# A change to a kernel

A Trainium2 kernel in raw Bass. Each change is traced through the code before it is run; then its result is given, and at the end why.

## The inputs

From the reference program:

~~~python
kernel_name = 'mk_conv_seq_d4_conv_nchw16_r4_045031'
~~~

The reference program's inputs, by name, type and shape:

~~~text
x: float32 [16, 16, 32, 32]
L0_conv_pn_g: float32 [1024]
L0_conv_pn_b: float32 [1024]
L0_conv_Wqk_p: float32 [1024, 2048]
L0_conv_Wv_p: float32 [1024, 1024]
L0_conv_conv_p_w: float32 [128, 1, 3, 3]
L0_conv_conv_p_b: float32 [128]
L0_conv_Wout_p: float32 [1024, 1024]
L0_conv_pln_g: float32 [1024]
L0_conv_pln_b: float32 [1024]
L0_conv_Wqk_w: float32 [1024, 2048]
L0_conv_wn_g: float32 [16384]
L0_conv_wn_b: float32 [16384]
L0_conv_Wv_w: float32 [16384, 1024]
L0_conv_conv_w_w: float32 [128, 1, 3, 3]
L0_conv_conv_w_b: float32 [128]
L0_conv_Wout_w: float32 [1024, 16384]
L1_conv_w1: float32 [16, 16, 3, 3]
L1_conv_b1: float32 [16]
L1_conv_w2: float32 [16, 16, 3, 3]
L1_conv_b2: float32 [16]
L2_conv_w1: float32 [16, 16, 3, 3]
L2_conv_b1: float32 [16]
L2_conv_w2: float32 [16, 16, 3, 3]
L2_conv_b2: float32 [16]
L3_conv_alpha_param: float32 []
L3_conv_beta_param: float32 []
~~~

## The kernel

This version passes the check below. Parts that the changes do not touch are left out, as marked.

~~~python
from contextlib import ExitStack
import concourse.bass as bass
from concourse import mybir
F32 = mybir.dt.float32
FR = mybir.dt.float32r
ALU = mybir.AluOpType
ACT = mybir.ActivationFunctionType
AX = mybir.AxisListType
P = 128
B, C, S = 16, 16, 32
HEADS = 8
PS = 8
PPW = S // PS
TOK = B * PPW * PPW
PD = PS * PS * C
WD = S * S * C
DH = PD // HEADS
KC = PD // P
TT = TOK // P
NBLK = TT * HEADS
BL = B // TT
G = 4
RG = S // G
WP = S + 2
ROWF = WP * B
ROW = S * B
NSLOT = 4
SLOTF = KC * 1024
PREFIX = ["q", "V0", "V1", "k", "V2", "V3", "V4", "v", "V5", "V6", "V7", "wq", "wk", "o"]
NV = WD // P // KC
NO = WD // 1024
V_FIRST = 8
STEPS = 10
NCH = 4
CC = C // NCH
HALF = ROW // 2
SLOTS = STEPS * NCH
LOOP_FROM = NCH + 3
LOOPS = (SLOTS + 1 - LOOP_FROM) // NCH
LOOP_END = LOOP_FROM + NCH * LOOPS
LN_EPS, D_EPS, DT = 1e-5, 1e-6, 0.01
LN2 = 0.6931471805599453
NCONV = 4
WB = 8
WAVES = S // WB
NPIECE = 4
QUAD = 32
def columns(w, layer):
    return (0 if w == 0 else WB * w - 1 - layer), (S if w == WAVES - 1 else WB * (w + 1) - 1 - layer)
def convs_after(s):
    if s == NO - 1:
        return [(WAVES - 1, layer) for layer in range(NCONV)]
    return [(w, s - G + 1 - G * w) for w in range(WAVES - 1) if 0 <= s - G + 1 - G * w < NCONV]
def halo_rows(eng, copy, shifts, w, layer, source, waits, halo_sem):
    a_, b_ = columns(w, layer)
    src, halo = source
    at = slice(a_ * B, b_ * B)
    cols = lambda part, g0, g1, dw: src[part, g0:g1, a_ + dw:b_ + dw, :].rearrange("p g w b -> p g (w b)")
    for semaphore, count in waits:
        eng.wait_ge(semaphore, count)
    for dw in shifts:
        copy(halo[dw * QUAD:(dw + 1) * QUAD, 1:G, at], cols(slice(P - QUAD, P), 0, G - 1, dw)).then_inc(halo_sem, 1)
    for n, dw in enumerate(shifts):
        eng.wait_ge(halo_sem, (w * NCONV + layer) * 2 * len(shifts) + n + 1)
        copy(halo[dw * QUAD:dw * QUAD + C, 0:G - 1, at], cols(slice(0, C), 1, G, dw)).then_inc(halo_sem, 1)
def pairs_done(w, layer, h):
    return (w * NCONV // 2 + layer // 2) * 2 + h + 1
PARAMS = [("pn_g", KC), ("pn_b", KC), ("pln_g", KC), ("pln_b", KC), ("wn_g", P), ("wn_b", P),
# ... lines 69 to 74 left out
NPARAM = _at
UX = ((1, "SV"), (-1, "-SV"))
UY = ((0, "2DV"), (1, "DV"), (-1, "DV"))
UXY = ((2, "DS"), (1, "2DS"), (-1, "-2DS"), (-2, "-DS"))
UYY = ((0, "6DD"), (1, "4DD"), (-1, "4DD"), (2, "DD"), (-2, "DD"))
UXX = ((0, "-2SS"), (2, "SS"), (-2, "SS"))
MATS = ["SV", "-SV", "DV", "2DV", "SS", "-2SS", "DS", "2DS", "-2DS", "-DS", "DD", "4DD", "6DD"]
NF = (S - 2) * B
EDGE_BANK = (3, 4, 0, 1)
NVM = 2 * len(MATS) * P
def build(nc, x_patch, x_window, x_conv, params, wqk_p, wv_p, wout_p, wqk_w, wv_w, wout_w,
          conv_band, conv_halo, vmats, edge, out):
    with ExitStack() as ctx:
        def sb(name, cols):
            return ctx.enter_context(nc.sbuf_tensor(name, [P, cols], F32))
        def sem(name):
            return ctx.enter_context(nc.semaphore(name))
        with ExitStack() as shared:
            vmr = shared.enter_context(nc.sbuf_tensor("vmr", [P, NVM], FR))
            u_parts = shared.enter_context(nc.sbuf_tensor("u_parts", [P, 2 * NCH * ROWF], FR))
        ring = sb("ring", NSLOT * SLOTF)
        prm = sb("prm", NPARAM)
        ones = sb("ones", P)
        xw = sb("xw", P * B + B)
        xa = sb("xa", G * ROWF)
        reg_a = sb("reg_a", 2048)
        reg_b = sb("reg_b", 2048)
        reg_c = sb("reg_c", 2048)
        reg_d = sb("reg_d", G * ROWF)
        reg_e = sb("reg_e", 2048)
        reg_f = sb("reg_f", 2048)
        reg_g = sb("reg_g", 2048)
        small = sb("small", 896)
        bank = ctx.enter_context(nc.psum_tensor("bank", [P, 8, 512], F32))
        def par(name):
            a, b = COL[name]
            return prm[:, a:b]
        ident = par("ident")
        pick = par("mask")
        slot = [ring[:, r * SLOTF:(r + 1) * SLOTF].rearrange("p (k n) -> p k n", k=KC) for r in range(NSLOT)]
        fl = reg_a[:, :].rearrange("p (k t) -> p k t", k=KC)
        prob = reg_a[:, :].rearrange("p (i k) -> p i k", i=NBLK)
        sq = reg_b[:, :].rearrange("p (k t) -> p k t", k=KC)
# ... lines 118 to 123 left out
        wsq = reg_g[:, :].rearrange("p (k b) -> p k b", b=B)
        pf_t = reg_g[:, :].rearrange("p (i t) -> p i t", i=NBLK)
        xwk = xw[:, 0:P * B].rearrange("p (k b) -> p k b", b=B)
# ... lines 127 to 129 left out
        def sm(cols):
            at[0] += cols
            return small[:, at[0] - cols:at[0]]
        rstd_p, patch_part, patch_part2 = (reg_c[:, n * TOK:(n + 1) * TOK] for n in range(1, 4))
        wsum, wsq_sum, wrstd, pl_sum, pl_sq_sum, pl_rstd = (sm(B) for _ in range(6))
        pl = sm(KC * B)
        pl_sq = reg_f[:, 0:KC * B]
        pln = sm(KC * 2 * B)
        negmax, psum_exp, pinv = sm(NBLK), sm(NBLK), sm(NBLK)
        logit, lmax, wexp, wwt, omd, fct, line, ds, nds = (sm(2) for _ in range(9))
        eps_ln = sm(1)
# ... lines 141 to 143 left out
        ld_patch, ld_prm, ld_win, ld_img = sem("ld_patch"), sem("ld_prm"), sem("ld_win"), sem("ld_img")
        ld_slot = [sem(f"ld_slot{r}") for r in range(NSLOT)]
        ld_band, ld_vm = sem("ld_band"), sem("ld_vm")
        pe = {n: sem("pe_" + n) for n in (
            "slot_used", "patch_mean", "patch_var", "win_mean", "pool", "win_var", "pl_mean", "pl_var", "qkv",
            "scores", "vt", "pt", "attn", "out", "ds", "conv", "fld1", "fld2", "edge", "chunk")}
        ve = {n: sem("ve_" + n) for n in (
            "order", "consts", "patch_part", "patch_centred", "fl", "win_sums", "win_centred", "win_sq_sums", "xw", "pl_sums",
            "pl_sq_sums", "pln", "negmax", "prob", "pf", "dsl", "stage", "conv", "bank_turn", "img",
            "clip1", "clip2", "num", "slope", "outer", "cross", "kh", "diff", "clipd", "u", "scales", "fin", "halo", "u_in")}
        ac = {n: sem("ac_" + n) for n in (
            "order", "patch_sq", "patch_std", "fl", "win_sq", "win_std", "pl_std", "qkv", "vt", "exp", "pt", "rows",
            "wwk", "wv", "conv", "p2", "sqr", "lnw", "psq", "w15", "lnd", "inv", "low_end", "ends", "x3", "pad", "hi", "halo", "u_in")}
        po = {n: sem("po_" + n) for n in ("zero", "stat", "bandz", "pick", "vm", "padz", "lo", "cxy", "m", "absum", "hn")}
        ld_last, st_out = [sem(f"ld_last{n}") for n in range(NPIECE)], sem("st_out")
        block = ctx.enter_context(nc.Block())
        stat = reg_e
        STATF = KC * B + B
        stat_v = [reg_e[:, 1024 + m * STATF:1024 + (m + 1) * STATF] for m in range(4)]
        CB = (RG + 2) * C
        bands = reg_c[:, 0:3 * NCONV * CB].rearrange("p (m n) -> p m n", n=CB)
        hmats = xw[:, 0:2 * NCONV * P].rearrange("p (m n) -> p m n", n=P)
        halo_of = {0: reg_e[:, :].rearrange("p (g n) -> p g n", g=G), 1: reg_f[:, :].rearrange("p (g n) -> p g n", g=G)}
        def halo_source(layer):
            return (xa4, halo_of[0]) if layer % 2 == 0 else (xb4, halo_of[1])
        def halo_waits(w, layer):
            if layer == 0:
                return [(ve["stage"], G * (w + 1)), (po["zero"], 4)]
            before = ve if layer % 2 == 0 else ac
            return [(before["conv"], pairs_done(w, layer - 1, 1))]
        la = [NVM + 2 * NCH * ROWF]
        def arena(cols):
            la[0] += cols
            return ring[:, la[0] - cols:la[0]]
# ... lines 178 to 186 left out
        vm = ring[:, la[0]:la[0] + NVM]
        fld = dual(5 * NF)
        p2, cxy, mxy, slope = dual(NF), dual(NF), dual(NF), dual(NF)
# ... lines 190 to 196 left out
        def bank_set(q):
            return 5 - 5 * q
        def fields_in(q, n, m=1):
            return bank[:, bank_set(q) + n:bank_set(q) + n + m, 0:NF]
        def mat(name, first):
            n = MATS.index(name) + (0 if first else len(MATS))
            return vmr[:, n * P:(n + 1) * P]
        def slot_ready(eng, k):
            eng.wait_ge(ld_slot[k % NSLOT], 16 * (k // NSLOT + 1))
        k0 = len(PREFIX)
        k1 = k0 + NV - V_FIRST
        U_PREFIX = V_FIRST + 2
        U_V = U_PREFIX + NV - V_FIRST
        U_ALL = U_V + NO
        released, n_v = [], 0
        for kind in PREFIX:
            if kind in ("q", "k", "v"):
                released.append((pe["qkv"], 4 * (("q", "k", "v").index(kind) + 1)))
            elif kind == "o":
                released.append((pe["out"], 4))
            else:
                n_v += 1
                released.append((pe["slot_used"], n_v))
        @block.sync
        def _(sp):
            sp.dma_start(reg_a[:, :], x_patch).then_inc(ld_patch, 16)
            sp.dma_start(xw[:, 0:P * B], x_window).then_inc(ld_win, 16)
            vslot = 0
            for k, kind in enumerate(PREFIX + ["V"] * NSLOT):
                if k >= NSLOT:
                    sp.wait_ge(*released[k - NSLOT])
                if kind in ("q", "k"):
                    n0 = 0 if kind == "q" else PD
                    src = wqk_p.rearrange("(p k) n -> p k n", k=KC)[:, :, n0:n0 + PD]
                elif kind == "v":
                    src = wv_p.rearrange("(p k) n -> p k n", k=KC)
                elif kind == "o":
                    src = wout_p.rearrange("(h d) n -> d h n", d=DH)
                elif kind in ("wq", "wk"):
                    src = wqk_w[("wq", "wk").index(kind)].rearrange("p (k n) -> p k n", k=KC)
                else:
                    src = wv_w[vslot].rearrange("p (k n) -> p k n", k=KC)
                    vslot += 1
                sp.dma_start(slot[k % NSLOT], src).then_inc(ld_slot[k % NSLOT], 16)
            with sp.Fori(1, (NV - V_FIRST) // NSLOT) as i:
                for m in range(NSLOT):
                    sp.wait_ge(pe["slot_used"], i * NSLOT + (U_PREFIX + m - NSLOT + 1))
                    r = (k0 + m) % NSLOT
                    sp.dma_start(ring[:, r * SLOTF:(r + 1) * SLOTF], wv_w[i * NSLOT + (V_FIRST + m)]).then_inc(ld_slot[r], 16)
            with sp.Fori(0, NO // NSLOT - 1) as i:
                for m in range(NSLOT):
                    sp.wait_ge(pe["slot_used"], i * NSLOT + (U_V + m - NSLOT + 1))
                    r = (k1 + m) % NSLOT
                    sp.dma_start(ring[:, r * SLOTF:(r + 1) * SLOTF], wout_w[i * NSLOT + m]).then_inc(ld_slot[r], 16)
            for s_ in range(NO - NSLOT, NO):
                sp.wait_ge(pe["slot_used"], U_V + s_ - NSLOT + 1)
                r = (k1 + s_) % NSLOT
                if s_ < NO - 1:
                    sp.dma_start(ring[:, r * SLOTF:(r + 1) * SLOTF], wout_w[s_]).then_inc(ld_slot[r], 16)
            for n in range(NPIECE):
                sp.dma_start(ring[:, r * SLOTF + n * SLOTF // NPIECE:r * SLOTF + (n + 1) * SLOTF // NPIECE],
                             wout_w[NO - 1, :, n * SLOTF // NPIECE:(n + 1) * SLOTF // NPIECE]).then_inc(ld_last[n], 16)
            sp.wait_ge(pe["slot_used"], U_ALL)
            sp.dma_start(vm, vmats).then_inc(ld_vm, 16)
            sp.dma_start(edge_m, edge).then_inc(ld_vm, 16)
            for x in range(NCH):
                sp.wait_ge(ve["fin"], x + 1)
                sp.dma_start(out[x * P:(x + 1) * P, :], x3[:, x, :]).then_inc(st_out, 16)
            sp.wait_ge(st_out, 16 * NCH)
        @block.tensor
        def _(te):
            def used(ins):
                ins.then_inc(pe["slot_used"], 1)
            def all_sum(dst, src, ready, value, signal):
                te.wait_ge(ready, value)
                te.matmul(dst, ones[:, :], src, start=True, stop=True).then_inc(pe[signal], 1)
            def project_t(k, first, between=None):
                slot_ready(te, k)
                for h in range(HEADS):
                    if h == HEADS // 2 and between:
                        between()
                    n = first + h // 2
                    if h % 2 == 0 and n >= 2:
                        te.wait_ge(ac["qkv"], n - 1)
                    for c in range(KC):
                        if first == 0 and h == 0:
                            te.wait_ge(ac["fl"], c + 1)
                        ins = te.matmul(bank[:, 4 + n % 2, (h % 2) * TOK:(h % 2 + 1) * TOK],
                                        slot[k % NSLOT][:, c, h * DH:(h + 1) * DH], fl[:, c, :],
                                        start=(c == 0), stop=(c == KC - 1))
                    if h % 2 == 1:
                        ins.then_inc(pe["qkv"], 1)
            def thin(k, lhs, b_, n0, start, stop, pieces=False):
                for c in range(KC):
                    if pieces and c % (KC // NPIECE) == 0:
                        te.wait_ge(ld_last[c // (KC // NPIECE)], 16)
                    for j in range(4):
                        ins = te.matmul(bank[32 * j:32 * j + 32, b_, n0:n0 + 256], lhs(c),
                                        slot[k % NSLOT][:, c, 256 * j:256 * j + 256],
                                        start=start and c == 0, stop=stop and c == KC - 1, skip_group_check=True)
                return ins
            def v_slot(s):
                k = PREFIX.index(f"V{s}")
                slot_ready(te, k)
                used(thin(k, lambda c: xw[:, (s * KC + c) * B:(s * KC + c) * B + 2 * B], 7, 0, s == 0, False))
            te.wait_ge(ve["consts"], 1)
            te.wait_ge(ld_prm, 16)
            all_sum(bank[:, 0, 0:TOK], patch_part, ve["patch_part"], 1, "patch_mean")
            all_sum(bank[:, 2, 0:B], wsum, ve["win_sums"], 1, "win_mean")
            te.wait_ge(ve["win_sums"], 2)
            te.matmul(bank[:, 3, :], par("pool"), reg_g[:, 0:512], start=True, stop=True).then_inc(pe["pool"], 1)
            all_sum(bank[:, 1, 0:TOK], patch_part2, ve["patch_part"], 2, "patch_var")
            def window_sums():
                te.wait_ge(ve["patch_centred"], 1)
                all_sum(bank[:, 0, 0:B], wsq_sum, ve["win_sq_sums"], 1, "win_var")
                all_sum(bank[:, 1, 0:B], pl_sum, ve["pl_sums"], 1, "pl_mean")
            project_t(PREFIX.index("q"), 0, window_sums)
            te.wait_ge(ve["xw"], 1)
            v_slot(0)
            v_slot(1)
            all_sum(bank[:, 2, 0:B], pl_sq_sum, ve["pl_sq_sums"], 1, "pl_var")
            project_t(PREFIX.index("k"), 4)
            for n in range(2, 5):
                v_slot(n)
# ... lines 321 to 326 left out
                    ins = te.matmul(bank[:, 4 + n % 2, :], fl[:, c, t * P:(t + 1) * P],
                                    slot[kv % NSLOT][:, c, half * 512:(half + 1) * 512], start=(c == 0), stop=(c == KC - 1))
                ins.then_inc(pe["qkv"], 1)
            te.wait_ge(ac["pl_std"], 1)
            te.wait_ge(ve["pln"], 1)
            te.wait_ge(ac["qkv"], 8)
            for i in range(NBLK):
                t, h = i // HEADS, i % HEADS
# ... lines 335 to 358 left out
            for i in range(NBLK):
# ... lines 360 to 363 left out
                                prob_t[:, i, :], start=True, stop=True, skip_group_check=True)
                if i % 4 == 3:
                    ins.then_inc(pe["attn"], 1)
            for k, n0 in ((PREFIX.index("wq"), 0), (PREFIX.index("wk"), 256)):
                slot_ready(te, k)
                used(thin(k, lambda c: pln[:, c * 2 * B:(c + 1) * 2 * B], 6, n0, True, True))
            ko = PREFIX.index("o")
            slot_ready(te, ko)
            te.wait_ge(ve["pf"], 4)
# ... lines 373 to 380 left out
            te.wait_ge(ve["dsl"], 2)
            te.matmul(bank[:, 3, 0:64], reg_b[:, 0:P], ident.rearrange("p (g b) -> p g b", g=G)[:, :, 0:B],
                      start=True, stop=True).then_inc(pe["ds"], 1)
            with te.Fori(0, (NV - V_FIRST) // NSLOT) as i:
                for m in range(NSLOT):
                    te.wait_ge(ld_slot[(k0 + m) % NSLOT], i * 16 + 16 * ((k0 + m) // NSLOT + 1))
                    te.wait_ge(po["stat"], i * NSLOT + (m + 1))
                    used(thin(k0 + m, lambda c: stat_v[m][:, c * B:(c + 2) * B], 7, 0, False, False))
            def conv(w, layer):
                a_, b_ = columns(w, layer)
                src, halo = halo_source(layer)
                out_ = lambda g: bank[:, g, 0:(b_ - a_) * B]
                for g in range(G):
                    if layer % 2:
                        te.wait_ge(ac["conv"], pairs_done(w, layer - 1, g // 2))
                    elif layer:
                        te.wait_ge(ve["conv"], pairs_done(w, layer - 1, g // 2))
                    elif w:
                        te.wait_ge(ve["conv"], pairs_done(w - 1, NCONV - 1, g // 2))
                    for dw in range(3):
                        te.matmul(out_(g), bands[:, layer * 3 + dw, C:C + P],
                                  src[:, g, a_ + dw:b_ + dw, :], start=(dw == 0), stop=False)
                te.wait_ge(ac["halo"], 2 * (w * NCONV + layer + 1))
                te.wait_ge(ve["halo"], 4 * (w * NCONV + layer + 1))
                for g in range(G):
                    te.matmul(out_(g), hmats[0:6 * C, layer + (NCONV if g == G - 1 else 0), :], halo[0:6 * C, g, a_ * B:b_ * B],
                              start=False, stop=True).then_inc(pe["conv"], 1)
            def chunk_rows(x, g, half):
                w0 = half * S // 2
                return te.matmul(bank[QUAD * g:QUAD * (g + 1), 4 + x, (1 - half) * HALF:(2 - half) * HALF],
                                 pick[:, x * QUAD:(x + 1) * QUAD],
                                 xa4[:, g, 1 + w0:1 + w0 + S // 2, :], start=True, stop=True, skip_group_check=True)
# ... lines 413 to 440 left out
            def stencil(dst, part, first, terms, high):
                p3 = part.rearrange("p (w b) -> p w b", b=B)
                for n, (off, m) in enumerate(terms):
                    last = te.matmul(dst[:, 0:NF], mat(m, first), p3[:, 2 + off:S + off, :],
                                     start=(high and n == 0), stop=(not high and n == len(terms) - 1))
                return last
# ... lines 447 to 481 left out
        def _(v):
            n_order = [0]
            def then(ins):
                n_order[0] += 1
                ins.then_inc(ve["order"], 1)
                v.wait_ge(ve["order"], n_order[0])
            def kb(row, k):
                return row.unsqueeze(1).to_broadcast([P, k, row.shape[1]])
            then(v.memset(ones[:, :], 1.0))
            then(v.memset(eps_ln, LN_EPS))
            then(v.memset(xw[:, P * B:], 0.0))
            v.memset(pln, 0.0).then_inc(ve["consts"], 1)
            v.wait_ge(ve["consts"], 1)
            v.wait_ge(ld_patch, 16)
            v.tensor_reduce(patch_part, fl.rearrange("p k t -> p t k"), AX.X, ALU.add).then_inc(ve["patch_part"], 1)
            v.wait_ge(ld_win, 16)
            v.tensor_reduce(wsum, xwk.rearrange("p k b -> p b k"), AX.X, ALU.add).then_inc(ve["win_sums"], 1)
            v.wait_ge(pe["patch_mean"], 1)
            mean = reg_c[:, 0:TOK]
            then(v.tensor_scalar(mean, bank[:, 0, 0:TOK], 1.0 / PD, None, ALU.mult))
            v.tensor_tensor(fl, fl, kb(mean, KC), ALU.subtract).then_inc(ve["patch_centred"], 1)
            for w2 in range(2):
                ins = v.tensor_reduce(reg_g[:, w2 * 256:(w2 + 1) * 256],
                                      xw[:, w2 * 1024:(w2 + 1) * 1024].rearrange("p (w n) -> p n w", w=4), AX.X, ALU.add)
                if w2 == 0:
                    then(ins)
            ins.then_inc(ve["win_sums"], 1)
            v.wait_ge(ac["patch_sq"], 1)
            v.tensor_reduce(patch_part2, sq.rearrange("p k t -> p t k"), AX.X, ALU.add).then_inc(ve["patch_part"], 1)
            v.wait_ge(ac["patch_std"], 1)
            v.wait_ge(ld_prm, 16)
            v.wait_ge(ve["patch_centred"], 1)
            then(v.reciprocal(rstd_p, rstd_p))
            for c in range(KC):
                v.scalar_tensor_tensor(fl[:, c, :], fl[:, c, :], par("pn_g")[:, c:c + 1], rstd_p,
                                       ALU.mult, ALU.mult).then_inc(ve["fl"], 1)
            v.wait_ge(pe["win_mean"], 1)
            v.wait_ge(ve["win_sums"], 2)
            then(v.tensor_scalar(wsum, bank[:, 2, 0:B], 1.0 / WD, None, ALU.mult))
            v.wait_ge(pe["pool"], 1)
            v.tensor_tensor(xwk, xwk, kb(wsum, P), ALU.subtract).then_inc(ve["win_centred"], 1)
            for q in range(4):
                then(v.tensor_copy(pl[32 * q:32 * q + 32, :], bank[32 * q:32 * q + 32, 3, q * P:(q + 1) * P]))
            pl3 = pl.rearrange("p (k b) -> p k b", b=B)
            plq3 = pl_sq.rearrange("p (k b) -> p k b", b=B)
            v.tensor_reduce(pl_sum, pl3.rearrange("p k b -> p b k"), AX.X, ALU.add).then_inc(ve["pl_sums"], 1)
            v.wait_ge(ac["win_sq"], 1)
            v.tensor_reduce(wsq_sum, wsq.rearrange("p k b -> p b k"), AX.X, ALU.add).then_inc(ve["win_sq_sums"], 1)
            v.wait_ge(pe["pl_mean"], 1)
            then(v.tensor_scalar(pl_sum, bank[:, 1, 0:B], 1.0 / PD, None, ALU.mult))
            then(v.tensor_tensor(pl3, pl3, kb(pl_sum, KC), ALU.subtract))
            then(v.tensor_tensor(pl_sq, pl, pl, ALU.mult))
            v.tensor_reduce(pl_sq_sum, plq3.rearrange("p k b -> p b k"), AX.X, ALU.add).then_inc(ve["pl_sq_sums"], 1)
            v.wait_ge(ac["win_std"], 1)
            v.wait_ge(ve["win_centred"], 1)
            then(v.reciprocal(wrstd, wrstd))
            then(v.tensor_tensor(xwk, xwk, kb(wrstd, P), ALU.mult))
            then(v.tensor_tensor(xwk, xwk, par("wn_g").unsqueeze(2).to_broadcast([P, P, B]), ALU.mult))
            v.tensor_tensor(xwk, xwk, par("wn_b").unsqueeze(2).to_broadcast([P, P, B]), ALU.add).then_inc(ve["xw"], 1)
            v.wait_ge(ac["pl_std"], 1)
            then(v.reciprocal(pl_rstd, pl_rstd))
            then(v.tensor_tensor(pl3, pl3, kb(pl_rstd, KC), ALU.mult))
            then(v.tensor_tensor(pl3, pl3, par("pln_g").unsqueeze(2).to_broadcast([P, KC, B]), ALU.mult))
            v.tensor_tensor(pln.rearrange("p (k b) -> p k b", b=2 * B)[:, :, 0:B], pl3,
                            par("pln_b").unsqueeze(2).to_broadcast([P, KC, B]), ALU.add).then_inc(ve["pln"], 1)
            for n in range(4):
                v.wait_ge(pe["scores"], n + 1)
                if n == 0:
# ... lines 550 to 587 left out
                v.wait_ge(pe["attn"], n + 1)
                v.tensor_tensor(pf_t[:, 4 * n:4 * n + 4, :], pf_t[:, 4 * n:4 * n + 4, :],
                                bank[:, n, :].rearrange("p (i k) -> p i k", k=P), ALU.add).then_inc(ve["pf"], 1)
            v.wait_ge(pe["slot_used"], U_PREFIX)
            v.wait_ge(ac["wwk"], 1)
            qk = reg_b[:, 256:512]
            then(v.tensor_tensor(qk, bank[:, 6, 0:256], reg_b[:, 0:256], ALU.mult))
# ... lines 595 to 638 left out
            def conv(w, layer):
                a_, b_ = columns(w, layer)
                for h in range(2):
                    v.wait_ge(pe["conv"], (w * NCONV + layer) * G + 2 * h + 2)
                    xv = xa4[:, 2 * h:2 * h + 2, 1 + a_:1 + b_, :]
                    v.scalar_tensor_tensor(
                        xv, bank[:, 2 * h:2 * h + 2, 0:(b_ - a_) * B].rearrange("p g (w b) -> p g w b", b=B),
                        par("conv_b")[:, layer:layer + 1], xv, ALU.add, ALU.add).then_inc(ve["conv"], 1)
# ... lines 647 to 659 left out
            def f(par_, n, m=1):
                return fld[par_][:, n * NF:(n + m) * NF]
# ... lines 662 to 728 left out
        def _(a):
            a.dma_start(prm[:, :], params).then_inc(ld_prm, 16)
            nc.scalar.preload_act_table_set("sqrt_and_others")
            a.wait_ge(ve["consts"], 1)
            a.wait_ge(ve["patch_centred"], 1)
            a.activation(reg_b[:, :], reg_a[:, :], ACT.Square).then_inc(ac["patch_sq"], 1)
            a.wait_ge(pe["patch_var"], 1)
            a.activation(rstd_p, bank[:, 1, 0:TOK], ACT.Sqrt, bias=eps_ln, scale=1.0 / PD).then_inc(ac["patch_std"], 1)
            a.wait_ge(ld_prm, 16)
            for c in range(KC):
                a.wait_ge(ve["fl"], c + 1)
                a.activation(fl[:, c, :], fl[:, c, :], ACT.Identity, bias=par("pn_b")[:, c:c + 1]).then_inc(ac["fl"], 1)
            a.wait_ge(ve["win_centred"], 1)
            a.activation(reg_g[:, :], xw[:, 0:P * B], ACT.Square).then_inc(ac["win_sq"], 1)
            for n in range(4):
                if n == 2:
                    a.wait_ge(pe["win_var"], 1)
                    a.activation(wrstd, bank[:, 0, 0:B], ACT.Sqrt, bias=eps_ln, scale=1.0 / WD).then_inc(ac["win_std"], 1)
                a.wait_ge(pe["qkv"], n + 1)
                a.activation(reg_c[:, n * 512:(n + 1) * 512], bank[:, 4 + n % 2, :], ACT.Copy).then_inc(ac["qkv"], 1)
            a.wait_ge(po["zero"], 1)
            a.dma_start(xa4[:, :, 1:S + 1, :], x_conv.rearrange("p (g w b) -> p g w b", g=G, b=B)).then_inc(ld_img, 16)
            for n in range(4):
                a.wait_ge(pe["qkv"], 4 + n + 1)
                a.activation(reg_d[:, n * 512:(n + 1) * 512], bank[:, 4 + n % 2, :], ACT.Copy).then_inc(ac["qkv"], 1)
            a.wait_ge(pe["pl_var"], 1)
            a.activation(pl_rstd, bank[:, 2, 0:B], ACT.Sqrt, bias=eps_ln, scale=1.0 / PD).then_inc(ac["pl_std"], 1)
            for n in range(4):
                a.wait_ge(pe["qkv"], 8 + n + 1)
                a.activation(reg_e[:, n * 512:(n + 1) * 512], bank[:, 4 + n % 2, :], ACT.Copy).then_inc(ac["qkv"], 1)
# ... lines 759 to 765 left out
            for n in range(4):
                a.wait_ge(pe["pt"], n + 1)
                a.activation(reg_b[:, n * 512:(n + 1) * 512], bank[:, 4 + n % 2, :], ACT.Copy).then_inc(ac["pt"], 1)
            a.wait_ge(pe["slot_used"], U_PREFIX)
            a.activation(reg_b[:, 0:256], bank[:, 6, 256:512], ACT.Copy).then_inc(ac["wwk"], 1)
            a.wait_ge(ve["dsl"], 1)
            a.activation(wexp, logit, ACT.Exp).then_inc(ac["wwk"], 1)
# ... lines 773 to 795 left out
            def u_there(c):
                a.wait_ge(ac["u_in"], NCH + c // 2 + 1)
                if c % 2:
                    a.wait_ge(ve["u_in"], c // 2 + 1)
            def pad(k, c):
                a.wait_ge(ve["u"], k)
                a.activation(u3(c)[:, 1:S + 1:S - 1, :], u3(c)[:, 2:S:S - 3, :], ACT.Copy).then_inc(ac["pad"], 1)
            def high(k, c, later):
                if not later:
                    u_there(c)
                    a.activation(u_hi[c], u[c], ACT.Copy).then_inc(ac["hi"], 1)
                    return
                pad(k - NCH, c)
                a.wait_ge(ac["pad"], k - NCH)
                a.wait_ge(pe["fld2"], k - NCH)
                a.activation(u_hi[c][:, B:(S + 1) * B], u_in(c), ACT.Copy).then_inc(ac["hi"], 1)
# ... lines 812 to 859 left out
        def _(p):
            p.memset(xa[:, :], 0.0).then_inc(po["zero"], 1)
            p.wait_ge(pe["scores"], 4)
            p.memset(reg_d[:, :], 0.0).then_inc(po["zero"], 1)
            p.wait_ge(pe["attn"], 4)
            p.wait_ge(ve["xw"], 1)
            for m in range(NSLOT):
                n = V_FIRST + m
                p.tensor_copy(stat_v[m], xw[:, n * KC * B:n * KC * B + STATF]).then_inc(po["stat"], 1)
            with p.Fori(1, (NV - V_FIRST) // NSLOT) as i:
                for m in range(NSLOT):
                    p.wait_ge(pe["slot_used"], i * NSLOT + (U_PREFIX + m - NSLOT + 1))
                    p.tensor_copy(stat_v[m], xw[:, bass.ds(i * (NSLOT * KC * B) + (V_FIRST + m) * KC * B, STATF)])\
                        .then_inc(po["stat"], 1)
            p.wait_ge(ve["img"], TT)
            p.memset(bands, 0.0).then_inc(po["bandz"], 1)
            p.wait_ge(po["bandz"], 1)
            for r in range(RG):
# ... lines 878 to 896 left out
            p.tensor_copy(vmr[:, :], vm).then_inc(po["vm"], 1)
            def low(k, c, later=True):
                p.wait_ge(ac["hi"], k)
                at = slice(B, (S + 1) * B) if later else slice(0, ROWF)
                p.tensor_tensor(u_lo[c][:, at], u[c][:, at], u_hi[c][:, at].bitcast(F32),
                                ALU.subtract).then_inc(po["lo"], 1)
# ... lines 903 to 908 left out
                    p.tensor_tensor(abs_[n], ab[n][:, 0:NF], ab[n][:, NF:2 * NF], ALU.add).then_inc(po["absum"], 1)
                    p.wait_ge(po["absum"], k - 1)
                    p.tensor_tensor(num[n][:, NF:2 * NF], abs_[n], cxy[n], ALU.add).then_inc(po["hn"], 1)
# ... lines 912 to 915 left out
                    p.tensor_tensor(cxy[q], fld[q][:, 0:NF], fld[q][:, NF:2 * NF], ALU.mult).then_inc(po["cxy"], 1)
# ... lines 917 to 927 left out
def vertical_operators(np):
    sv = np.eye(S) * 2 + np.eye(S, k=1) + np.eye(S, k=-1)
    dv = np.eye(S, k=1) - np.eye(S, k=-1)
    edge = np.eye(S)
    edge[0], edge[S - 1] = edge[1], edge[S - 2]
    ops = {"SV": sv / 8, "DV": dv / 8, "SS": sv @ sv / 64, "DS": dv @ sv / 64, "DD": dv @ dv / 64}
    def op(name):
        factor = name[:-2]
        return {"": 1, "-": -1}.get(factor) or int(factor), ops[name[-2:]]
    four = lambda m: np.kron(m.T, np.eye(CC))
    mats = [four(op(n)[0] * op(n)[1]) for n in MATS] + [four(op(n)[0] * op(n)[1] @ edge) for n in MATS]
    return (np.concatenate(mats, 1).astype(np.float32), four(edge).astype(np.float32))
def kernel(**inputs):
# ... lines 941 to 964 left out
    cols = {
# ... lines 966 to 971 left out
        "conv_b": np.tile(conv_b.T, (RG, 1)),
# ... lines 973 to 982 left out
    for n in ("x_patch", "x_window", "x_conv", "params", "wqk_p", "wv_p", "wout_p", "wqk_w", "wv_w", "wout_w",
# ... lines 984 to 986 left out
        args.append(nc.dram_tensor(n, arrays[n].shape, F32, kind="ExternalInput").ap())
    args.append(nc.dram_tensor("out", (NCH * P, ROW), F32, kind="ExternalOutput").ap())
# ... lines 989 to 993 left out
~~~

## The check

Each version is built for the chip and then run in the instruction-level simulator with its race detector on. The run must end, and the outputs must be finite and agree with the reference within bounds. A version can fail by a data race, a semaphore race, a deadlock, NaN or inf, wrong values, a read of memory that it has not written, or a refusal by the build. The simulator fills memory that was never written with NaN and refuses most reads of bytes that still belong to an earlier tile. The race detector takes semaphore waits and drains, with what follows from them, as order. Queue order serves between TensorE's matmuls and transposes, except in the row-tile case below; on another engine it does not order a compute instruction's write after an earlier compute instruction's read, whatever the distance. It also counts as data races, when nothing orders them, two engines on one PSUM bank and 32-partition quadrant, reads included; two matmuls from different row tiles of one tiling mode into one bank and quadrant; and two Pool instructions in which different Q7 cores both read or both write the same 16 partitions, the cores being counted from each operand's start partition. A wait on an engine's compute instruction covers its earlier compute instructions. Most reads of SBUF or PSUM bytes last written under another tensor's name are refused, padding included.

## Change 1, to the kernel above

~~~diff
--- before.py
+++ after.py
@@ -26,10 +26,10 @@
 ROW = S * B
 NSLOT = 4
 SLOTF = KC * 1024
-PREFIX = ["q", "V0", "V1", "k", "V2", "V3", "V4", "v", "V5", "V6", "V7", "wq", "wk", "o"]
+PREFIX = ["wq", "q", "wk", "V0", "V1", "k", "V2", "V3", "V4", "v", "V5", "V6", "V7", "V8", "V9", "V10", "o",
+          "V11", "V12", "V13", "V14", "V15"]
 NV = WD // P // KC
 NO = WD // 1024
-V_FIRST = 8
 STEPS = 10
 NCH = 4
 CC = C // NCH
@@ -130,7 +130,7 @@
         def sm(cols):
             at[0] += cols
             return small[:, at[0] - cols:at[0]]
-        rstd_p, patch_part, patch_part2 = (reg_c[:, n * TOK:(n + 1) * TOK] for n in range(1, 4))
+        rstd_p = reg_c[:, TOK:2 * TOK]
         wsum, wsq_sum, wrstd, pl_sum, pl_sq_sum, pl_rstd = (sm(B) for _ in range(6))
         pl = sm(KC * B)
         pl_sq = reg_f[:, 0:KC * B]
@@ -148,18 +148,15 @@
             "slot_used", "patch_mean", "patch_var", "win_mean", "pool", "win_var", "pl_mean", "pl_var", "qkv",
             "scores", "vt", "pt", "attn", "out", "ds", "conv", "fld1", "fld2", "edge", "chunk")}
         ve = {n: sem("ve_" + n) for n in (
-            "order", "consts", "patch_part", "patch_centred", "fl", "win_sums", "win_centred", "win_sq_sums", "xw", "pl_sums",
+            "order", "consts", "patch_centred", "fl", "pool_sums", "win_sums", "win_centred", "win_sq_sums", "xw", "pl_sums",
             "pl_sq_sums", "pln", "negmax", "prob", "pf", "dsl", "stage", "conv", "bank_turn", "img",
             "clip1", "clip2", "num", "slope", "outer", "cross", "kh", "diff", "clipd", "u", "scales", "fin", "halo", "u_in")}
         ac = {n: sem("ac_" + n) for n in (
             "order", "patch_sq", "patch_std", "fl", "win_sq", "win_std", "pl_std", "qkv", "vt", "exp", "pt", "rows",
             "wwk", "wv", "conv", "p2", "sqr", "lnw", "psq", "w15", "lnd", "inv", "low_end", "ends", "x3", "pad", "hi", "halo", "u_in")}
-        po = {n: sem("po_" + n) for n in ("zero", "stat", "bandz", "pick", "vm", "padz", "lo", "cxy", "m", "absum", "hn")}
+        po = {n: sem("po_" + n) for n in ("zero", "bandz", "pick", "vm", "padz", "lo", "cxy", "m", "absum", "hn")}
         ld_last, st_out = [sem(f"ld_last{n}") for n in range(NPIECE)], sem("st_out")
         block = ctx.enter_context(nc.Block())
-        stat = reg_e
-        STATF = KC * B + B
-        stat_v = [reg_e[:, 1024 + m * STATF:1024 + (m + 1) * STATF] for m in range(4)]
         CB = (RG + 2) * C
         bands = reg_c[:, 0:3 * NCONV * CB].rearrange("p (m n) -> p m n", n=CB)
         hmats = xw[:, 0:2 * NCONV * P].rearrange("p (m n) -> p m n", n=P)
@@ -203,26 +200,24 @@
             return vmr[:, n * P:(n + 1) * P]
         def slot_ready(eng, k):
             eng.wait_ge(ld_slot[k % NSLOT], 16 * (k // NSLOT + 1))
-        k0 = len(PREFIX)
-        k1 = k0 + NV - V_FIRST
-        U_PREFIX = V_FIRST + 2
-        U_V = U_PREFIX + NV - V_FIRST
+        k1 = len(PREFIX)
+        U_W = 2
+        U_V = U_W + NV
         U_ALL = U_V + NO
-        released, n_v = [], 0
+        released, n_thin = [], 0
         for kind in PREFIX:
             if kind in ("q", "k", "v"):
                 released.append((pe["qkv"], 4 * (("q", "k", "v").index(kind) + 1)))
             elif kind == "o":
                 released.append((pe["out"], 4))
             else:
-                n_v += 1
-                released.append((pe["slot_used"], n_v))
+                n_thin += 1
+                released.append((pe["slot_used"], n_thin))
         @block.sync
         def _(sp):
             sp.dma_start(reg_a[:, :], x_patch).then_inc(ld_patch, 16)
             sp.dma_start(xw[:, 0:P * B], x_window).then_inc(ld_win, 16)
-            vslot = 0
-            for k, kind in enumerate(PREFIX + ["V"] * NSLOT):
+            for k, kind in enumerate(PREFIX):
                 if k >= NSLOT:
                     sp.wait_ge(*released[k - NSLOT])
                 if kind in ("q", "k"):
@@ -235,14 +230,8 @@
                 elif kind in ("wq", "wk"):
                     src = wqk_w[("wq", "wk").index(kind)].rearrange("p (k n) -> p k n", k=KC)
                 else:
-                    src = wv_w[vslot].rearrange("p (k n) -> p k n", k=KC)
-                    vslot += 1
+                    src = wv_w[int(kind[1:])].rearrange("p (k n) -> p k n", k=KC)
                 sp.dma_start(slot[k % NSLOT], src).then_inc(ld_slot[k % NSLOT], 16)
-            with sp.Fori(1, (NV - V_FIRST) // NSLOT) as i:
-                for m in range(NSLOT):
-                    sp.wait_ge(pe["slot_used"], i * NSLOT + (U_PREFIX + m - NSLOT + 1))
-                    r = (k0 + m) % NSLOT
-                    sp.dma_start(ring[:, r * SLOTF:(r + 1) * SLOTF], wv_w[i * NSLOT + (V_FIRST + m)]).then_inc(ld_slot[r], 16)
             with sp.Fori(0, NO // NSLOT - 1) as i:
                 for m in range(NSLOT):
                     sp.wait_ge(pe["slot_used"], i * NSLOT + (U_V + m - NSLOT + 1))
@@ -270,11 +259,11 @@
             def all_sum(dst, src, ready, value, signal):
                 te.wait_ge(ready, value)
                 te.matmul(dst, ones[:, :], src, start=True, stop=True).then_inc(pe[signal], 1)
-            def project_t(k, first, between=None):
+            def project_t(k, first, between={}):
                 slot_ready(te, k)
                 for h in range(HEADS):
-                    if h == HEADS // 2 and between:
-                        between()
+                    if h in between:
+                        between[h]()
                     n = first + h // 2
                     if h % 2 == 0 and n >= 2:
                         te.wait_ge(ac["qkv"], n - 1)
@@ -300,21 +289,33 @@
                 slot_ready(te, k)
                 used(thin(k, lambda c: xw[:, (s * KC + c) * B:(s * KC + c) * B + 2 * B], 7, 0, s == 0, False))
             te.wait_ge(ve["consts"], 1)
+            te.wait_ge(ld_patch, 16)
+            for c in range(KC):
+                ins = te.matmul(bank[:, 0, 0:TOK], ones[:, :], fl[:, c, :], start=(c == 0), stop=(c == KC - 1))
+            ins.then_inc(pe["patch_mean"], 1)
             te.wait_ge(ld_prm, 16)
-            all_sum(bank[:, 0, 0:TOK], patch_part, ve["patch_part"], 1, "patch_mean")
-            all_sum(bank[:, 2, 0:B], wsum, ve["win_sums"], 1, "win_mean")
-            te.wait_ge(ve["win_sums"], 2)
+            te.wait_ge(ve["pool_sums"], 1)
             te.matmul(bank[:, 3, :], par("pool"), reg_g[:, 0:512], start=True, stop=True).then_inc(pe["pool"], 1)
-            all_sum(bank[:, 1, 0:TOK], patch_part2, ve["patch_part"], 2, "patch_var")
-            def window_sums():
-                te.wait_ge(ve["patch_centred"], 1)
-                all_sum(bank[:, 0, 0:B], wsq_sum, ve["win_sq_sums"], 1, "win_var")
-                all_sum(bank[:, 1, 0:B], pl_sum, ve["pl_sums"], 1, "pl_mean")
-            project_t(PREFIX.index("q"), 0, window_sums)
+            for c in range(KC):
+                te.wait_ge(ac["patch_sq"], c // (KC // 2) + 1)
+                ins = te.matmul(bank[:, 1, 0:TOK], ones[:, :], sq[:, c, :], start=(c == 0), stop=(c == KC - 1))
+            ins.then_inc(pe["patch_var"], 1)
+            all_sum(bank[:, 2, 0:B], pl_sum, ve["pl_sums"], 1, "pl_mean")
+            def first_sums():
+                all_sum(bank[:, 1, 0:B], pl_sq_sum, ve["pl_sq_sums"], 1, "pl_var")
+                all_sum(bank[:, 0, 0:B], wsum, ve["win_sums"], 1, "win_mean")
+            def w_slot(kind):
+                k = PREFIX.index(kind)
+                slot_ready(te, k)
+                te.wait_ge(ve["pln"], 1)
+                used(thin(k, lambda c: pln[:, c * 2 * B:(c + 1) * 2 * B], 6, 256 * ("wq", "wk").index(kind), True, True))
+            def last_sum():
+                all_sum(bank[:, 2, 0:B], wsq_sum, ve["win_sq_sums"], 1, "win_var")
+            project_t(PREFIX.index("q"), 0, {2: first_sums, 4: lambda: w_slot("wq"), 6: last_sum})
+            w_slot("wk")
             te.wait_ge(ve["xw"], 1)
             v_slot(0)
             v_slot(1)
-            all_sum(bank[:, 2, 0:B], pl_sq_sum, ve["pl_sq_sums"], 1, "pl_var")
             project_t(PREFIX.index("k"), 4)
             for n in range(2, 5):
                 v_slot(n)
@@ -327,8 +328,6 @@
                     ins = te.matmul(bank[:, 4 + n % 2, :], fl[:, c, t * P:(t + 1) * P],
                                     slot[kv % NSLOT][:, c, half * 512:(half + 1) * 512], start=(c == 0), stop=(c == KC - 1))
                 ins.then_inc(pe["qkv"], 1)
-            te.wait_ge(ac["pl_std"], 1)
-            te.wait_ge(ve["pln"], 1)
             te.wait_ge(ac["qkv"], 8)
             for i in range(NBLK):
                 t, h = i // HEADS, i % HEADS
@@ -364,9 +363,8 @@
                                 prob_t[:, i, :], start=True, stop=True, skip_group_check=True)
                 if i % 4 == 3:
                     ins.then_inc(pe["attn"], 1)
-            for k, n0 in ((PREFIX.index("wq"), 0), (PREFIX.index("wk"), 256)):
-                slot_ready(te, k)
-                used(thin(k, lambda c: pln[:, c * 2 * B:(c + 1) * 2 * B], 6, n0, True, True))
+            for n in range(8, 11):
+                v_slot(n)
             ko = PREFIX.index("o")
             slot_ready(te, ko)
             te.wait_ge(ve["pf"], 4)
@@ -381,11 +379,8 @@
             te.wait_ge(ve["dsl"], 2)
             te.matmul(bank[:, 3, 0:64], reg_b[:, 0:P], ident.rearrange("p (g b) -> p g b", g=G)[:, :, 0:B],
                       start=True, stop=True).then_inc(pe["ds"], 1)
-            with te.Fori(0, (NV - V_FIRST) // NSLOT) as i:
-                for m in range(NSLOT):
-                    te.wait_ge(ld_slot[(k0 + m) % NSLOT], i * 16 + 16 * ((k0 + m) // NSLOT + 1))
-                    te.wait_ge(po["stat"], i * NSLOT + (m + 1))
-                    used(thin(k0 + m, lambda c: stat_v[m][:, c * B:(c + 2) * B], 7, 0, False, False))
+            for n in range(11, NV):
+                v_slot(n)
             def conv(w, layer):
                 a_, b_ = columns(w, layer)
                 src, halo = halo_source(layer)
@@ -492,58 +487,55 @@
             then(v.memset(xw[:, P * B:], 0.0))
             v.memset(pln, 0.0).then_inc(ve["consts"], 1)
             v.wait_ge(ve["consts"], 1)
-            v.wait_ge(ld_patch, 16)
-            v.tensor_reduce(patch_part, fl.rearrange("p k t -> p t k"), AX.X, ALU.add).then_inc(ve["patch_part"], 1)
             v.wait_ge(ld_win, 16)
-            v.tensor_reduce(wsum, xwk.rearrange("p k b -> p b k"), AX.X, ALU.add).then_inc(ve["win_sums"], 1)
-            v.wait_ge(pe["patch_mean"], 1)
-            mean = reg_c[:, 0:TOK]
-            then(v.tensor_scalar(mean, bank[:, 0, 0:TOK], 1.0 / PD, None, ALU.mult))
-            v.tensor_tensor(fl, fl, kb(mean, KC), ALU.subtract).then_inc(ve["patch_centred"], 1)
             for w2 in range(2):
                 ins = v.tensor_reduce(reg_g[:, w2 * 256:(w2 + 1) * 256],
                                       xw[:, w2 * 1024:(w2 + 1) * 1024].rearrange("p (w n) -> p n w", w=4), AX.X, ALU.add)
                 if w2 == 0:
                     then(ins)
-            ins.then_inc(ve["win_sums"], 1)
-            v.wait_ge(ac["patch_sq"], 1)
-            v.tensor_reduce(patch_part2, sq.rearrange("p k t -> p t k"), AX.X, ALU.add).then_inc(ve["patch_part"], 1)
-            v.wait_ge(ac["patch_std"], 1)
-            v.wait_ge(ld_prm, 16)
-            v.wait_ge(ve["patch_centred"], 1)
-            then(v.reciprocal(rstd_p, rstd_p))
-            for c in range(KC):
-                v.scalar_tensor_tensor(fl[:, c, :], fl[:, c, :], par("pn_g")[:, c:c + 1], rstd_p,
-                                       ALU.mult, ALU.mult).then_inc(ve["fl"], 1)
-            v.wait_ge(pe["win_mean"], 1)
-            v.wait_ge(ve["win_sums"], 2)
-            then(v.tensor_scalar(wsum, bank[:, 2, 0:B], 1.0 / WD, None, ALU.mult))
+            ins.then_inc(ve["pool_sums"], 1)
+            v.wait_ge(pe["patch_mean"], 1)
+            mean = reg_c[:, 0:TOK]
+            then(v.tensor_scalar(mean, bank[:, 0, 0:TOK], 1.0 / PD, None, ALU.mult))
+            for h in range(2):
+                part = fl[:, h * KC // 2:(h + 1) * KC // 2, :]
+                v.tensor_tensor(part, part, kb(mean, KC // 2), ALU.subtract).then_inc(ve["patch_centred"], 1)
             v.wait_ge(pe["pool"], 1)
-            v.tensor_tensor(xwk, xwk, kb(wsum, P), ALU.subtract).then_inc(ve["win_centred"], 1)
             for q in range(4):
                 then(v.tensor_copy(pl[32 * q:32 * q + 32, :], bank[32 * q:32 * q + 32, 3, q * P:(q + 1) * P]))
             pl3 = pl.rearrange("p (k b) -> p k b", b=B)
             plq3 = pl_sq.rearrange("p (k b) -> p k b", b=B)
             v.tensor_reduce(pl_sum, pl3.rearrange("p k b -> p b k"), AX.X, ALU.add).then_inc(ve["pl_sums"], 1)
-            v.wait_ge(ac["win_sq"], 1)
-            v.tensor_reduce(wsq_sum, wsq.rearrange("p k b -> p b k"), AX.X, ALU.add).then_inc(ve["win_sq_sums"], 1)
+            v.wait_ge(ac["patch_std"], 1)
+            v.wait_ge(ld_prm, 16)
+            v.wait_ge(ve["patch_centred"], 2)
+            then(v.reciprocal(rstd_p, rstd_p))
+            for c in range(KC):
+                v.scalar_tensor_tensor(fl[:, c, :], fl[:, c, :], par("pn_g")[:, c:c + 1], rstd_p,
+                                       ALU.mult, ALU.mult).then_inc(ve["fl"], 1)
             v.wait_ge(pe["pl_mean"], 1)
-            then(v.tensor_scalar(pl_sum, bank[:, 1, 0:B], 1.0 / PD, None, ALU.mult))
+            then(v.tensor_scalar(pl_sum, bank[:, 2, 0:B], 1.0 / PD, None, ALU.mult))
             then(v.tensor_tensor(pl3, pl3, kb(pl_sum, KC), ALU.subtract))
             then(v.tensor_tensor(pl_sq, pl, pl, ALU.mult))
             v.tensor_reduce(pl_sq_sum, plq3.rearrange("p k b -> p b k"), AX.X, ALU.add).then_inc(ve["pl_sq_sums"], 1)
+            v.tensor_reduce(wsum, xwk.rearrange("p k b -> p b k"), AX.X, ALU.add).then_inc(ve["win_sums"], 1)
+            v.wait_ge(ac["pl_std"], 1)
+            then(v.reciprocal(pl_rstd, pl_rstd))
+            then(v.tensor_tensor(pl3, pl3, kb(pl_rstd, KC), ALU.mult))
+            then(v.tensor_tensor(pl3, pl3, par("pln_g").unsqueeze(2).to_broadcast([P, KC, B]), ALU.mult))
+            v.tensor_tensor(pln.rearrange("p (k b) -> p k b", b=2 * B)[:, :, 0:B], pl3,
+                            par("pln_b").unsqueeze(2).to_broadcast([P, KC, B]), ALU.add).then_inc(ve["pln"], 1)
+            v.wait_ge(pe["win_mean"], 1)
+            then(v.tensor_scalar(wsum, bank[:, 0, 0:B], 1.0 / WD, None, ALU.mult))
+            v.tensor_tensor(xwk, xwk, kb(wsum, P), ALU.subtract).then_inc(ve["win_centred"], 1)
+            v.wait_ge(ac["win_sq"], 1)
+            v.tensor_reduce(wsq_sum, wsq.rearrange("p k b -> p b k"), AX.X, ALU.add).then_inc(ve["win_sq_sums"], 1)
             v.wait_ge(ac["win_std"], 1)
             v.wait_ge(ve["win_centred"], 1)
             then(v.reciprocal(wrstd, wrstd))
             then(v.tensor_tensor(xwk, xwk, kb(wrstd, P), ALU.mult))
             then(v.tensor_tensor(xwk, xwk, par("wn_g").unsqueeze(2).to_broadcast([P, P, B]), ALU.mult))
             v.tensor_tensor(xwk, xwk, par("wn_b").unsqueeze(2).to_broadcast([P, P, B]), ALU.add).then_inc(ve["xw"], 1)
-            v.wait_ge(ac["pl_std"], 1)
-            then(v.reciprocal(pl_rstd, pl_rstd))
-            then(v.tensor_tensor(pl3, pl3, kb(pl_rstd, KC), ALU.mult))
-            then(v.tensor_tensor(pl3, pl3, par("pln_g").unsqueeze(2).to_broadcast([P, KC, B]), ALU.mult))
-            v.tensor_tensor(pln.rearrange("p (k b) -> p k b", b=2 * B)[:, :, 0:B], pl3,
-                            par("pln_b").unsqueeze(2).to_broadcast([P, KC, B]), ALU.add).then_inc(ve["pln"], 1)
             for n in range(4):
                 v.wait_ge(pe["scores"], n + 1)
                 if n == 0:
@@ -588,7 +580,7 @@
                 v.wait_ge(pe["attn"], n + 1)
                 v.tensor_tensor(pf_t[:, 4 * n:4 * n + 4, :], pf_t[:, 4 * n:4 * n + 4, :],
                                 bank[:, n, :].rearrange("p (i k) -> p i k", k=P), ALU.add).then_inc(ve["pf"], 1)
-            v.wait_ge(pe["slot_used"], U_PREFIX)
+            v.wait_ge(pe["slot_used"], U_W)
             v.wait_ge(ac["wwk"], 1)
             qk = reg_b[:, 256:512]
             then(v.tensor_tensor(qk, bank[:, 6, 0:256], reg_b[:, 0:256], ALU.mult))
@@ -730,20 +722,25 @@
             a.dma_start(prm[:, :], params).then_inc(ld_prm, 16)
             nc.scalar.preload_act_table_set("sqrt_and_others")
             a.wait_ge(ve["consts"], 1)
-            a.wait_ge(ve["patch_centred"], 1)
-            a.activation(reg_b[:, :], reg_a[:, :], ACT.Square).then_inc(ac["patch_sq"], 1)
+            for h in range(2):
+                at_h = slice(h * KC * TOK // 2, (h + 1) * KC * TOK // 2)
+                a.wait_ge(ve["patch_centred"], h + 1)
+                a.activation(reg_b[:, at_h], reg_a[:, at_h], ACT.Square).then_inc(ac["patch_sq"], 1)
             a.wait_ge(pe["patch_var"], 1)
             a.activation(rstd_p, bank[:, 1, 0:TOK], ACT.Sqrt, bias=eps_ln, scale=1.0 / PD).then_inc(ac["patch_std"], 1)
             a.wait_ge(ld_prm, 16)
             for c in range(KC):
                 a.wait_ge(ve["fl"], c + 1)
                 a.activation(fl[:, c, :], fl[:, c, :], ACT.Identity, bias=par("pn_b")[:, c:c + 1]).then_inc(ac["fl"], 1)
-            a.wait_ge(ve["win_centred"], 1)
-            a.activation(reg_g[:, :], xw[:, 0:P * B], ACT.Square).then_inc(ac["win_sq"], 1)
             for n in range(4):
-                if n == 2:
+                if n == 1:
+                    a.wait_ge(pe["pl_var"], 1)
+                    a.activation(pl_rstd, bank[:, 1, 0:B], ACT.Sqrt, bias=eps_ln, scale=1.0 / PD).then_inc(ac["pl_std"], 1)
+                    a.wait_ge(ve["win_centred"], 1)
+                    a.activation(reg_g[:, :], xw[:, 0:P * B], ACT.Square).then_inc(ac["win_sq"], 1)
+                if n == 3:
                     a.wait_ge(pe["win_var"], 1)
-                    a.activation(wrstd, bank[:, 0, 0:B], ACT.Sqrt, bias=eps_ln, scale=1.0 / WD).then_inc(ac["win_std"], 1)
+                    a.activation(wrstd, bank[:, 2, 0:B], ACT.Sqrt, bias=eps_ln, scale=1.0 / WD).then_inc(ac["win_std"], 1)
                 a.wait_ge(pe["qkv"], n + 1)
                 a.activation(reg_c[:, n * 512:(n + 1) * 512], bank[:, 4 + n % 2, :], ACT.Copy).then_inc(ac["qkv"], 1)
             a.wait_ge(po["zero"], 1)
@@ -751,8 +748,6 @@
             for n in range(4):
                 a.wait_ge(pe["qkv"], 4 + n + 1)
                 a.activation(reg_d[:, n * 512:(n + 1) * 512], bank[:, 4 + n % 2, :], ACT.Copy).then_inc(ac["qkv"], 1)
-            a.wait_ge(pe["pl_var"], 1)
-            a.activation(pl_rstd, bank[:, 2, 0:B], ACT.Sqrt, bias=eps_ln, scale=1.0 / PD).then_inc(ac["pl_std"], 1)
             for n in range(4):
                 a.wait_ge(pe["qkv"], 8 + n + 1)
                 a.activation(reg_e[:, n * 512:(n + 1) * 512], bank[:, 4 + n % 2, :], ACT.Copy).then_inc(ac["qkv"], 1)
@@ -766,7 +761,8 @@
             for n in range(4):
                 a.wait_ge(pe["pt"], n + 1)
                 a.activation(reg_b[:, n * 512:(n + 1) * 512], bank[:, 4 + n % 2, :], ACT.Copy).then_inc(ac["pt"], 1)
-            a.wait_ge(pe["slot_used"], U_PREFIX)
+            a.wait_ge(pe["slot_used"], U_W)
+            a.wait_ge(pe["attn"], 4)
             a.activation(reg_b[:, 0:256], bank[:, 6, 256:512], ACT.Copy).then_inc(ac["wwk"], 1)
             a.wait_ge(ve["dsl"], 1)
             a.activation(wexp, logit, ACT.Exp).then_inc(ac["wwk"], 1)
@@ -861,16 +857,6 @@
             p.memset(xa[:, :], 0.0).then_inc(po["zero"], 1)
             p.wait_ge(pe["scores"], 4)
             p.memset(reg_d[:, :], 0.0).then_inc(po["zero"], 1)
-            p.wait_ge(pe["attn"], 4)
-            p.wait_ge(ve["xw"], 1)
-            for m in range(NSLOT):
-                n = V_FIRST + m
-                p.tensor_copy(stat_v[m], xw[:, n * KC * B:n * KC * B + STATF]).then_inc(po["stat"], 1)
-            with p.Fori(1, (NV - V_FIRST) // NSLOT) as i:
-                for m in range(NSLOT):
-                    p.wait_ge(pe["slot_used"], i * NSLOT + (U_PREFIX + m - NSLOT + 1))
-                    p.tensor_copy(stat_v[m], xw[:, bass.ds(i * (NSLOT * KC * B) + (V_FIRST + m) * KC * B, STATF)])\
-                        .then_inc(po["stat"], 1)
             p.wait_ge(ve["img"], TT)
             p.memset(bands, 0.0).then_inc(po["bandz"], 1)
             p.wait_ge(po["bandz"], 1)
~~~

### Trace

1. The hunks in order.
- `PREFIX` grows to 22 entries, with `wq` and `wk` first and `V8` to `V15` inside. `V_FIRST` goes.
- `patch_part` and `patch_part2` in `reg_c` go, as do `po["stat"]` and `stat_v` in `reg_e`. `pool_sums` comes in.
- `k1`, `U_W` and `U_V` replace the old constants. `released` counts every thin slot. The sync load loop for late V slots goes.
- TensorE: patch sums become eight-step matmuls into banks 0 and 1. `pl_mean` moves to bank 2, `pl_var` to 1, `win_mean` to 0 and `win_var` to 2. `wq`/`wk` products enter bank 6 early. V8 to V15 read `xw` directly.
- VectorE is reordered, with centring in halves. ScalarE squares in halves and moves `pl_std` and `win_std`; the `wwk` copy gains `a.wait_ge(pe["attn"], 4)`. The Pool stat copies and their waits go.

2. Ring indices. NV = 16384/128/8 = 16 and NO = 16. The order is wq 0, q 1, wk 2, V0 3, V1 4, k 5, V2–V4 6–8, v 9, V5–V10 10–15, o 16, V11–V15 17–21. So `k1` = 22, equal to the old 14 + 8, and `U_V` = 2 + 16 = 18, equal to the old 10 + 8. The unprinted tail that uses `k1` and `U_V` keeps its numbers.

3. Is a slot ever refilled too early? First trips: k=4 waits slot_used 1 (wq), k=5 waits qkv 4 (q), k=6 waits 2 (wk). Middle: k=13 waits qkv 12 (v in slot 1), k=16 waits 10 (V7 in slot 0), k=17 waits 11 (V8). Last: k=20 waits `pe["out"]` 4, k=21 waits 14 (V11). The first wout load, k=22 in slot 2, waits 18-4+1 = 15, the count after V12 at k=18. `ld_slot[2]` then needs 16*(22//4+1) = 96; k=2,6,10,14,18,22 is six loads. TensorE uses thin slots in the order wq, wk, V0 onward, so the counts match. V5 to V7 fall in an unprinted part that the diff leaves alone.

4. Patch mean. `te.wait_ge(ld_patch, 16)` and `ve["consts"]` precede the reads of `fl` and `ones`. Bank 0 takes 256 fp32 columns, start at c=0 and stop at c=7. VectorE lost its `ld_patch` wait, but `v.wait_ge(pe["patch_mean"], 1)` carries it and also covers the TensorE reads before `fl` is overwritten.

5. Halves: h*KC//2 gives 0:4 and 4:8; ScalarE uses columns 0:1024 and 1024:2048 of `reg_b`. TensorE waits `patch_sq` 1 for c=0..3 and 2 for c=4..7. The scaling of `fl` follows `ac["patch_std"]`, which covers both square reads.

6. Do the swapped banks collide?
- Bank 1: ScalarE reads `patch_var`. `pl_var` writes after `ve["pl_sq_sums"]`, issued after VectorE waited `patch_std`.
- Bank 0: the `win_mean` write follows `ve["win_sums"]`, past the mean read.
- Bank 2: the `pl_sum` read is followed by `then`, well before `win_sq_sums` admits `win_var`.
- ScalarE reads bank 1 for `pl_std` and bank 2 for `win_std` before its `qkv` increments 2 and 4. The scores phase waits `ac["qkv"]` 8, so those reads are covered.

7. Can the first projection deadlock? TensorE finishes h=0,1 and posts qkv 1. At h=2 it needs `pl_sq_sums`; VectorE gets there with `pl_mean`, issued before the projection. ScalarE copies n=0, then needs `pl_var` from h=2. VectorE takes `pl_std`, makes `pln`, takes `win_mean`, posts `win_centred`. ScalarE posts `win_sq` and copies n=1. At h=4 wq needs `pln`, which does not depend on later TensorE work, then `ac["qkv"]` 1. At h=6 `win_sq_sums` arrives, then `ac["qkv"]` 2. ScalarE at n=3 needs `win_var`, posted at h=6. `xw` follows `win_std`. No cycle.

8. `reg_g` holds the pool sums, then squares. The square is behind `win_centred`, issued after VectorE waited `pe["pool"]`. `xwk` is reduced into `wsum` and subtracted in place later: the intervening `then` and `pe["win_mean"]` order the write after the read. `ac["win_sq"]` protects it before the `wrstd` product. `rstd_p` is overwritten by the first qkv copy only after `pe["qkv"]` 1, which sits behind all eight `ac["fl"]` and so all eight `ve["fl"]`.

9. Bank 6 now holds wq/wk through attention. Printed attention uses are bank n for n in 0..3 and `4 + n % 2`; bank 7 accumulates V. Lines 335 to 358 are not visible, so a use of bank 6 there cannot be excluded or assumed. The second `start` in bank 6 clears bits over the bank, not data, as the Trainium skill's PSUM page states, so the finished wq columns survive.

10. The wait for `slot_used` 2 can pass before attention. Does the `wwk` copy overwrite `reg_b` while it feeds attention? The new `a.wait_ge(pe["attn"], 4)` closes that. VectorE writes `qk` after `ac["wwk"]`, so it inherits the order.

11. Direct V reads. `v_slot(15)` at c=7 reads columns 2032:2064, exactly `xw`'s width; the last 16 are zeroed before `consts`. All bytes are written before `ve["xw"]`. Bank 7 still starts only at s=0, c=0.

12. In the printed code Pool no longer waits on slot_used. Could the `hmats` load into `xw[:, 0:1024]` race with V reads? The loader is not printed. V0 to V7 read columns 0:1040 and V8 to V15 read from 1024 up, so only V0 to V7 overlap. Those precede V8 and `o` on TensorE. `ve["img"]` is for the staged patch image, which would rest on `pe["out"]`, itself covering them. `reg_e` loses its stat copies, leaving only attention's reads before reuse, also ahead of `out`. The `img` producer itself is unprinted.

13. Other leftovers. A remaining use of `po["stat"]`, `k0` or `U_PREFIX` would raise an error, but none remains in the printed code. Space does not grow, and `V14` waiting on `out` is safe since TensorE runs `o` before V11.

14. Weighing: no printed fault found. The riskiest new access is the `reg_b` write after the weakened slot_used wait, closed by `a.wait_ge(pe["attn"], 4)`. The residual doubts are the unprinted uses of bank 6 and the order of the `xw` and `reg_e` reuse. The forecast is a pass.

Verdict before the run: it passes the check (chance of passing: 80 in 100).

### Result

The version passed the check. It also gave the right result on a Trainium2 chip.

## Why change 1 passed

A near version failed with a data race:

~~~text
RaceCondition: Single-core race (core 0)
READ(reg_b) without proper synchronization with prior op WRITE(reg_b) which is Activation instruction #53, but this READ is only synchronized with Activation instructions through #50.
Prior Instruction I-3192 : ACT Activation wait:S[pe_slot_used]>=2 out=[dt.float32@reg_b_set:[[2048, 128], [1, 256]]] in=[dt.float32@bank_set+3328:[[4096, 128], [1, 256]], 0, 1, 0] func=ActivationFunctionType.Copy  update:S[ac_wwk]++1
[cut]
~~~

From that version to this one:

~~~diff
--- before.py
+++ after.py
@@ -763,4 +763,5 @@
                 a.activation(reg_b[:, n * 512:(n + 1) * 512], bank[:, 4 + n % 2, :], ACT.Copy).then_inc(ac["pt"], 1)
             a.wait_ge(pe["slot_used"], U_W)
+            a.wait_ge(pe["attn"], 4)
             a.activation(reg_b[:, 0:256], bank[:, 6, 256:512], ACT.Copy).then_inc(ac["wwk"], 1)
             a.wait_ge(ve["dsl"], 1)
~~~

The riskiest place is ScalarE's `a.activation(reg_b[:, 0:256], bank[:, 6, 256:512], ACT.Copy)`. It overwrites columns that the `pt` copies filled.

Before the change, its wait was `slot_used` 10. TensorE then issued `wq` and `wk` after the attention loop, so count 10 also covered the attention reads. Now both products run around the first projection, so `slot_used` reaches 2 long before attention. It proves bank 6 ready but says nothing about `reg_b`.

The added `a.wait_ge(pe["attn"], 4)` restores that order. The fourth increment is on the matmul at i = 15, and a wait on an engine's compute instruction covers its earlier compute ones. Adding the line is the only difference from the near version.

Without it, the message names the `wwk` copy, Activation #53, with `wait:S[pe_slot_used]>=2` and 256 columns of `reg_b`. The read is ordered only through #50. The message does not name the reader; it is likely an attention matmul, whose operand lines are partly left out.

The rule comes from the check and the message: a semaphore wait or a drain, or what follows from them, must order a compute instruction's overwrite after another engine's earlier read. The Trainium skill's overview says the same of the engines, which run in parallel and synchronise only through semaphores. This version also gave the right result on the chip; the near version on a chip is not run.

The trace in hindsight. The forecast was right. Step 10 decided it: it saw that `slot_used` 2 can pass before attention and named `a.wait_ge(pe["attn"], 4)` as what closes it. The recount agrees: 22 entries in `PREFIX`, `U_V` 18, wait 15 for the first wout load, 96 on `ld_slot[2]`, and columns 2032:2064 for the last V read. Steps 9 and 12 rested on left-out lines: other uses of bank 6, the `hmats` loader and the producer of `ve["img"]`. Step 12's link from `img` to `pe["out"]` was a guess. The pass settles these doubts for the simulator's checks without showing which unprinted line orders them.

To carry over. When a matmul moves ahead of another phase, check each wait on its completion count for other reads that the old position also covered, especially reads of a buffer the waiting engine then overwrites.
